# Re-layout of the buffers lent inside w_lo, with the expert-1 weight split moved ahead of the early scatters and the ACT, DVE, Pool and SP schedules adjusted to match

A Trainium2 kernel in raw Bass, reviewed for correctness before it was run.

## The reference

~~~python
import numpy as np
import jax
import jax.numpy as jnp
def _softmax(x, axis=-1):
    return jax.nn.softmax(x, axis=axis)
def _gelu(x):
    return jax.nn.gelu(x, approximate=True)
def _silu(x):
    return jax.nn.silu(x)
def _sigmoid(x):
    return jax.nn.sigmoid(x)
def _layernorm(x, axis=-1, eps=1e-05):
    m = jnp.mean(x, axis=axis, keepdims=True)
    v = jnp.var(x, axis=axis, keepdims=True)
    return (x - m) / jnp.sqrt(v + eps)
def _scatter_add(tgt, idx, src, axis=0):
    return tgt.at[idx].add(src)
def _segment_sum(src, seg, n):
    return jax.ops.segment_sum(src, seg, n)
kernel_name = 'mk_adaln_ffn_d1_seqx_r4_611d1b'
def setup_inputs(seed: int=0):
    np.random.seed(seed)
    _w = jnp.asarray
    def _rec_inputs():
        import jax
        import jax.numpy as jnp
        _rk = jax.random.key(seed)
        x = -7.109e-05 + 0.9999 * jax.random.normal(jax.random.fold_in(_rk, 1), (64, 64, 1024), jnp.float32)
        _lenS = 64 - jax.random.randint(jax.random.fold_in(_rk, 7), (64,), 0, max(1, 64 // 4) + 1, jnp.int32)
        _lenS2 = 64 - jax.random.randint(jax.random.fold_in(_rk, 8), (64,), 0, max(1, 64 // 4) + 1, jnp.int32)
        itok_B_0_15 = jax.random.randint(jax.random.fold_in(_rk, 11), (64,), 0, 16, jnp.int32)
        return (x, itok_B_0_15)
    x, itok_B_0_15 = _rec_inputs()
    def _L0_cond_setup():
        import jax, jax.numpy as jnp
        import numpy as np
        NUM_CONDITIONS = 16
        IN_CH = 64
        OUT_CH = 64
        B = 64
        T = 1024
        key = jax.random.key(seed)
        k_x, k_w, k_c = jax.random.split(key, 3)
        x = jax.random.normal(k_x, (B, IN_CH, T), dtype=jnp.float32)
        bound = float(np.sqrt(6.0 / IN_CH))
        weights = jax.random.uniform(k_w, (NUM_CONDITIONS, IN_CH, OUT_CH), dtype=jnp.float32, minval=-bound, maxval=bound)
        condition = jax.random.randint(k_c, (B,), 0, NUM_CONDITIONS, dtype=jnp.int64)
        return {'x': x, 'weights': weights, 'condition': condition}
    _L0_cond_all = _L0_cond_setup()
    _L0_cond_in = {k: v for k, v in _L0_cond_all.items() if k in ('weights',)}
    del _L0_cond_all
    def _L0_ffn_setup():
        import jax, jax.numpy as jnp
        import numpy as np
        TOP_K = 2
        key = jax.random.key(seed)
        k0, k1, k2 = jax.random.split(key, 3)
        B, S, D, H, E = (4, 512, 1024, 1024, 8)
        sc = 1.0 / np.sqrt(D).astype(np.float32)
        x = jax.random.normal(k0, (B, S, D), dtype=jnp.float32)
        W_gate = jax.random.normal(k1, (D, E), dtype=jnp.float32) * sc
        b_gate = jnp.zeros((E,), dtype=jnp.float32)
        W_e = jax.random.normal(k2, (E, D, H), dtype=jnp.float32) * sc
        b_e = jnp.zeros((E, H), dtype=jnp.float32)
        return {'x': x, 'W_gate': W_gate, 'b_gate': b_gate, 'W_e': W_e, 'b_e': b_e}
    _L0_ffn_all = _L0_ffn_setup()
    _L0_ffn_in = {k: v for k, v in _L0_ffn_all.items() if k in ('W_gate', 'b_gate', 'W_e', 'b_e')}
    del _L0_ffn_all
    return {'x': x, 'itok_B_0_15': itok_B_0_15, 'L0_cond_weights': _L0_cond_in['weights'], 'L0_ffn_W_gate': _L0_ffn_in['W_gate'], 'L0_ffn_b_gate': _L0_ffn_in['b_gate'], 'L0_ffn_W_e': _L0_ffn_in['W_e'], 'L0_ffn_b_e': _L0_ffn_in['b_e']}
def reference(x, itok_B_0_15, L0_cond_weights, L0_ffn_W_gate, L0_ffn_b_gate, L0_ffn_W_e, L0_ffn_b_e):
    import jax
    import jax.numpy as jnp
    def _L0_cond_ref(x, weights, condition):
        import jax, jax.numpy as jnp
        import numpy as np
        NUM_CONDITIONS = 16
        IN_CH = 64
        OUT_CH = 64
        B = 64
        T = 1024
        W = weights[condition]
        return jnp.einsum('bct,bcd->bdt', x, W)
    def _L0_ffn_ref(x, W_gate, b_gate, W_e, b_e):
        import jax, jax.numpy as jnp
        import numpy as np
        TOP_K = 2
        logits = x @ W_gate + b_gate
        _, top_idx = jax.lax.top_k(logits, TOP_K)
        y_all = jax.nn.relu(jnp.einsum('bsd,edh->bseh', x, W_e) + b_e)
        y = jnp.take_along_axis(y_all, top_idx[..., None], axis=2)
        return y.mean(axis=2)
    x = x + _L0_ffn_ref(_L0_cond_ref(x, L0_cond_weights, itok_B_0_15), L0_ffn_W_gate, L0_ffn_b_gate, L0_ffn_W_e, L0_ffn_b_e)
    return x
_drawn_inputs = setup_inputs
def setup_inputs(seed=0):
    import zlib
    import numpy as np
    out = dict(_drawn_inputs(seed))
    spreads = {'L0_ffn_b_gate': (0.0, 0.1), 'L0_ffn_b_e': (0.0, 0.1)}
    factors = {}
    for name, (base, spread) in spreads.items():
        noise = np.random.default_rng([zlib.crc32(name.encode()), seed]).standard_normal(out[name].shape)
        drawn = base * np.exp(spread * noise) if base else spread * noise
        out[name] = jnp.asarray(drawn.astype(out[name].dtype))
    for name, factor in factors.items():
        out[name] = (out[name] * factor).astype(out[name].dtype)
    return out
~~~

## The kernel before

This version passed the check below.

Parts that the change does not touch are left out, as marked.

~~~python
from contextlib import ExitStack
import numpy as np
import concourse.bass as bass
from concourse import mybir
from concourse.alu_op_type import AluOpType as ALU
P = 128
F32, F32R, BF16 = mybir.dt.float32, mybir.dt.float32r, mybir.dt.bfloat16
I32, U32, F16 = mybir.dt.int32, mybir.dt.uint32, mybir.dt.float16
ACTF = mybir.ActivationFunctionType
AX = mybir.AxisListType
BANK = 512
class Chain:
    def __init__(self, eng, sem):
        self.eng, self.sem, self.n = eng, sem, 0
    def __call__(self, ins):
        self.n += 1
        ins.then_inc(self.sem, 1)
        self.eng.wait_ge(self.sem, self.n)
def build(nc, x, itok, cond_w, gate_w, gate_b, exp_w, exp_b, out, y_dram, table):
    B, C, D = x.shape
    NCOND = cond_w.shape[0]
    E, _, H = exp_w.shape
    TOK = B * C
    PAIR = P // C
    KD = D // P
    NH = H // BANK
    NTILE = TOK // P
    G = 4
    NG = NTILE // G
    EARLY = 7
    FIRST = 3
    TPE = TOK // P
    NT = 2 * TOK // P + E - 1 + EARLY
    NL = NT + 7
    COLS = E * TPE
    Q = 4
    R = P // Q
    DQ = D // Q
    NB = D // R
    WARM = 40
    RAW = 4
    HALF = RAW * H
    SURE = 2 * TOK // P
    OS = 4
    x_rows = x.rearrange("b c t -> (b c) t")
    y_parts = y_dram.rearrange("n (q c) -> (n q) c", q=Q)
    w_rows = exp_w.rearrange("e (k p) h -> (e k p) h", p=P)
    with ExitStack() as ctx:
        def sb(name, shape, dt=F32):
            return ctx.enter_context(nc.sbuf_tensor(name, shape, dt))
        def pb(name, shape, dt=F32):
            return ctx.enter_context(nc.psum_tensor(name, shape, dt))
        def sem(name):
            return ctx.enter_context(nc.semaphore(name))
        with ExitStack() as lent:
            def lend(name, shape, dt=F32):
                return lent.enter_context(nc.sbuf_tensor(name, shape, dt))
            lend("w_hi_0", [P, 2 * HALF])
            turned = lend("turned", [P, 2, NB, P])
        w_hi = sb("w_hi", [P, 4 * HALF], F32R)
        with ExitStack() as lent:
            lend("w_lo_0", [P, 2 * HALF])
            wgb = lend("wgb", [P, NB, R])
            wgc = lend("wgc", [P, NB, E])
            LT = lend("LT", [P, P])
            ident = lend("ident", [P, P])
            o_first = lend("o_first", [P, FIRST, D])
            negs = lend("negs", [1, P])
            from_q = lend("from_q", [P, EARLY, Q], U32)
            spread = lend("spread", [P, P])
            spread_a = lend("spread_a", [P, Q, P])
            counts = lend("counts", [P, COLS], F16)
            place_hot = lend("place_hot", [P, 2, Q, P], F16)
            tile_hot = lend("tile_hot", [P, 2, Q, COLS], F16)
        w_lo = sb("w_lo", [P, 4 * HALF], F32R)
        ys = sb("ys", [P, G, D])
        raw = sb("raw", [P, RAW, H])
        rows = sb("rows", [P, G, D])
        a_hi = sb("a_hi", [P, 2, D], F32R)
        a_lo = sb("a_lo", [P, 2, D], F32R)
        bias = sb("bias", [P, 2 * H])
        idx_all = sb("idx_all", [P, Q, COLS], U32)
        idx_row = sb("idx_row", [P, COLS], U32)
        idx_g = sb("idx_g", [P, 2, Q], U32)
        idx_s = sb("idx_s", [P, OS], U32)
        first = sb("first", [P, EARLY], U32)
        first_f = sb("first_f", [P, EARLY])
        first_to = sb("first_to", [P, EARLY], U32)
        behind = sb("behind", [P, EARLY], U32)
        part_q = sb("part_q", [P, 1])
        tile_e = sb("tile_e", [1, NL], I32)
        tile_s = sb("tile_s", [1, NL], I32)
        tile_c = sb("tile_c", [1, NL], I32)
        tiles_n = sb("tiles_n", [1, 1], I32)
        late_n = sb("late_n", [1, 1], I32)
        stack = sb("stack", [P, Q * E])
        toks_i = sb("toks_i", [P, Q * G], I32)
# ... lines 98 to 140 left out
        used = [0]
        def word(n, parts=P):
            at = used[0]
            used[0] += n
            return words[0:parts, at:at + n]
        L2 = word(Q * E).rearrange("p (g e) -> p g e", g=Q)
        eq = word(Q * E).rearrange("p (g e) -> p g e", g=Q)
        oh = word(2 * Q * E).rearrange("p (r g e) -> p r g e", r=2, g=Q)
        picked = word(2 * Q * E).rearrange("p (r g e) -> p r g e", r=2, g=Q)
        ge_at = words[0:1, used[0]:used[0] + NL * (E - 1)]
        cond = word(B, parts=1).bitcast(I32)
        slot_tok, slot_high = ys[:, 0, 0:COLS], ys[:, 0, COLS:2 * COLS]
        slot_src = ys[:, 0, 2 * COLS:3 * COLS].bitcast(U32)
        count_i = bias[:, 0:COLS].bitcast(I32)
        ge = ge_at.rearrange("p (t e) -> p t e", t=NL)
        assert used[0] - B + NL * (E - 1) <= COLS * Q
# ... lines 157 to 184 left out
        s_all, s_over, s_gone = sem("s_all"), sem("s_over"), sem("s_gone")
        s_hi, s_split, s_bias = sem("s_hi"), sem("s_split"), sem("s_bias")
        s_to = sem("s_to")
        s_zt, s_ahi, s_alo, s_mm = sem("s_zt"), sem("s_ahi"), sem("s_alo"), sem("s_mm")
# ... lines 189 to 191 left out
        STORES = range(NTILE - G, NTILE)
        left = range(0, NTILE - G, 2)
        SPLITS = {5: 0, 7: 1, 10: 2, 13: 3, 16: 4, 19: 5, 23: 6, 26: 7}
        GATE = {G * g + 5: g for g in range(NG - 1)}
        UNSTACK = {G * g + 6: g for g in range(NG - 1)}
        RANKS = {G * g + 8: g for g in range(NG - 2)}
        TABLE = {G * g + 9: g for g in range(NG - 2)}
        PART = {G * t + 10: t for t in range(NG - 2)}
        SHARE = {G * t + 11: t for t in range(NG - 2)}
        HIGH = G * G * P
# ... lines 202 to 206 left out
        def out_of(t):
            n, half, m = t
            return o_first[:, n, :] if isinstance(n, int) and n < FIRST else o_sb[m]
        def guard(eng):
            n = eng.value_load(tiles_n[0:1, 0:1], min_val=SURE, max_val=NT)
            def there(t, do):
                with eng.If(n > t):
                    do()
            return there
        def always(t, do):
            do()
        with nc.Block() as block:
            @block.sync
            def _(sp):
                def load(n):
                    sp.dma_start(rows[:, n % G, :], x_rows[n * P:(n + 1) * P, :]).then_inc(s_xin[n % G], 16)
                def store(n):
                    sp.wait_ge(s_xin[n % G], n // G * 16 + 16)
                    sp.dma_start(out[n * P:(n + 1) * P, :], rows[:, n % G, :]).then_inc(s_xout[n % G], 16)
                def load_bias(e):
                    sp.dma_start(bias[:, bass.ds((e % 2) * H, H)],
                                 exp_b[bass.ds(e, 1), :].rearrange("o h -> (o h)").partition_broadcast(P)
                                 ).then_inc(s_bias, 16)
                def load_chunk(e, k):
                    sp.dma_start(raw[:, k % RAW, :], w_rows[bass.ds(e * D + k * P, P), :]).then_inc(s_raw[k % RAW], 16)
                def copy(c):
                    if c >= 2:
                        sp.wait_ge(s_copy[c % 2], c // 2 * 16)
                    at = slice(left[c] * P, (left[c] + 2) * P)
                    sp.dma_start(out[at, :].rearrange("(o r) d -> r o d", o=2),
                                 x_rows[at, :].rearrange("(o r) d -> r o d", o=2)).then_inc(s_copy[c % 2], 16)
                sp.dma_start(cond, itok).then_inc(s_cw, 16)
                for i in range(PAIR):
                    sp.dma_start(cw[C * i:C * (i + 1), :, :], cond_w.rearrange("n c d -> c n d")).then_inc(s_cw, 16)
                for n in range(G):
                    load(n)
                for a in range(Q):
                    sp.dma_start(gb[:, a * E:(a + 1) * E], gate_b.rearrange("(o e) -> o e", o=1)).then_inc(s_gb, 16)
                for n in range(NTILE):
                    if n in STORES:
                        store(n)
                    else:
                        sp.wait_ge(s_y, n + 1)
                        load(n + G)
                copy(0)
                copy(1)
                sp.dma_start(out[TOK:TOK + P, :], x_rows[0:P, :]).then_inc(s_pad, 16)
                sp.wait_ge(s_split, KD)
                load_bias(0)
                for c in range(2, len(left)):
                    copy(c)
                sp.wait_ge(s_alo, EARLY)
                sp.wait_ge(s_bias, 16)
                load_bias(1)
                sp.wait_ge(s_zt, EARLY)
                sp.wait_ge(s_sched, 1)
                sp.wait_ge(s_bd, NTILE * PAIR)
                for k in range(RAW):
                    load_chunk(1, k)
                for t in range(EARLY):
                    sp.wait_ge(s_early[t], 16)
                    sp.sem_inc(s_gone, 1)
                for k in range(RAW, KD):
                    sp.wait_ge(s_split, KD + k - RAW + 1)
                    load_chunk(1, k)
                with sp.Fori(2, E, 1) as e:
                    for k in range(KD):
                        sp.wait_ge(s_split, e * KD + (k - RAW + 1))
                        sp.sem_inc(s_sp, 1)
                        load_chunk(e, k)
                    sp.wait_ge(s_split, e * KD + 1)
                    sp.sem_inc(s_sp, 1)
                    load_bias(e)
                sp.wait_ge(s_bias, 16 * E)
            @block.gpsimd
            def _(pool):
                own = Chain(pool, s_clr)
                own(nc.gpsimd.memset(ident[:, :], 0.0))
                nc.gpsimd.memset(ones, 1.0)
                own(nc.gpsimd.memset(ones_f, 1.0))
                nc.gpsimd.affine_select(out=ident[:, :], in_=ident[:, :], compare_op=ALU.not_equal, fill=1.0,
                                        base=0, pattern=[[-1, P]], channel_multiplier=1)
                own(nc.gpsimd.affine_select(out=before, in_=ones_f, compare_op=ALU.is_gt, fill=0.0,
                                            base=0, pattern=[[1, P]], channel_multiplier=-1))
                nc.gpsimd.iota(rev_i[:, :], pattern=[[-1, E]], base=E, channel_multiplier=0)
                nc.gpsimd.iota(short_i[:, :], pattern=[[0, 1]], base=0, channel_multiplier=1)
                own(nc.gpsimd.iota(it_i, pattern=[[1, NL]], base=0, channel_multiplier=0))
                pool.sem_inc(s_const, 1)
                nc.gpsimd.iota(count_i, pattern=[[1, COLS]], base=0, channel_multiplier=0)
                own(nc.gpsimd.iota(toks_i[:, :], pattern=[[G * P, G], [R, Q]], base=1, channel_multiplier=1))
                pool.sem_inc(s_const, 1)
                own(nc.gpsimd.memset(zero, 0.0))
                pool.dma_start(y_dram[0:1, :], zero).then_inc(s_spare, 16)
                def load_first(k):
                    if k < RAW:
                        pool.wait_ge(s_y, 2 * k + 1)
                    if k == 2:
                        pool.wait_ge(s_const, 3)
                    if k == 3:
                        pool.wait_ge(s_spare, 16)
                    if k >= RAW:
                        pool.wait_ge(s_split, k - RAW + 1)
                    pool.dma_start(chunk[k % RAW], w_rows[k * P:(k + 1) * P, :]).then_inc(s_raw0[k % RAW], 16)
                def split_first(k):
                    pool.wait_ge(s_hi, k + 1)
                    nc.gpsimd.tensor_tensor(w_lo[:, k * H:(k + 1) * H], chunk[k % RAW], w_hi[:, k * H:(k + 1) * H],
                                            ALU.subtract).then_inc(s_split, 1)
                def early(t):
                    if t < 2:
                        pool.wait_ge(s_split, RAW + t + 1)
                    else:
                        pool.wait_ge(s_zt, t - 1)
                    for s in range(G):
                        pool.wait_ge(s_yout[s], 16 * (t + 1))
                    pool.wait_ge(s_from, t + 1)
                    for a in range(Q):
                        pool.indirect_dma_start(
                            out=fetched[t % 2][:, a * DQ:(a + 1) * DQ], out_offset=None,
                            in_=y_parts[0:(1 + (t + 1) * G * P) * Q, :],
                            in_offset=bass.IndirectOffsetOnAxis(ap=from_q[:, t, a:a + 1], axis=0)
                            ).then_inc(s_yx[t % 2], 16)
                def gather(t):
                    n, half, m = t
                    slot = m % 2
                    c = pool.value_load(tile_c[0:1, bass.ds(n, 1)], min_val=0, max_val=COLS - 1)
                    nc.gpsimd.tensor_copy(idx_g[:, slot, :].unsqueeze(2), idx_all[:, :, bass.ds(c, 1)]).then_inc(s_ixg, 1)
                    pool.wait_ge(s_ixg, n - (EARLY - 1))
                    pool.sem_inc(s_step, 1)
                    for a in range(Q):
                        pool.indirect_dma_start(
                            out=rows[:, slot, a * DQ:(a + 1) * DQ], out_offset=None, in_=y_parts[0:(1 + TOK) * Q, :],
                            in_offset=bass.IndirectOffsetOnAxis(ap=idx_g[:, slot, a:a + 1], axis=0)
                            ).then_inc(s_yg[slot], 16)
                def regather(t):
                    pool.wait_ge(s_zt, t[0] - 1)
                    gather(t)
                def scatter_early(t):
                    if t:
                        pool.wait_ge(s_early[t - 1], 16)
                    pool.wait_ge(s_out, t + 1)
                    pool.wait_ge(s_to, 1)
                    pool.indirect_dma_start(
                        out=out, out_offset=bass.IndirectOffsetOnAxis(ap=first_to[:, t:t + 1], axis=0),
                        in_=out_of(tile(0, t)), in_offset=None, compute_op=ALU.add).then_inc(s_early[t], 16)
                def scatter(t):
                    n, half, m = t
                    if isinstance(n, int) and n == EARLY:
                        pool.wait_ge(s_early[EARLY - 1], 16)
                    else:
                        pool.wait_ge(s_add, (n - EARLY) * 16)
                        pool.sem_inc(s_gone, 1)
                    c = pool.value_load(tile_c[0:1, bass.ds(n, 1)], min_val=0, max_val=COLS - 1)
                    nc.gpsimd.tensor_copy(idx_s[:, m:m + 1], idx_row[:, bass.ds(c, 1)]).then_inc(s_ixs, 1)
                    pool.wait_ge(s_ixs, n - (EARLY - 1))
                    pool.wait_ge(s_out, n + 1)
                    pool.sem_inc(s_step, 1)
                    pool.indirect_dma_start(
                        out=out, out_offset=bass.IndirectOffsetOnAxis(ap=idx_s[:, m:m + 1], axis=0),
                        in_=o_sb[m], in_offset=None, compute_op=ALU.add).then_inc(s_add, 16)
                for k in range(RAW):
                    load_first(k)
                for k in range(RAW):
                    split_first(k)
                    load_first(RAW + k)
                split_first(4)
                early(0)
                split_first(5)
                early(1)
                split_first(6)
                split_first(7)
                for t in range(2, EARLY):
                    early(t)
                for s in range(2):
                    pool.wait_ge(s_xout[s], 16 * (len(STORES) // G))
                for s in range(G):
                    pool.wait_ge(s_yout[s], 16 * NG)
                pool.wait_ge(s_idx, 1)
                gather(tile(0, EARLY))
                gather(tile(0, EARLY + 1))
                for j in range(2):
                    pool.wait_ge(s_copy[j], (len(left) + 1 - j) // 2 * 16)
                for s in range(2, G):
                    pool.wait_ge(s_xout[s], 16 * (len(STORES) // G))
                pool.wait_ge(s_pad, 16)
                scatter_early(0)
                regather(tile(0, 9))
                scatter_early(1)
                scatter_early(2)
                scatter_early(3)
                regather(tile(0, 10))
                scatter_early(4)
                regather(tile(0, 11))
                scatter_early(5)
                scatter_early(6)
                pool.wait_ge(s_idx, 2)
                scatter(tile(0, 7))
                with pool.Fori(2, (SURE - 4) // 4, 1) as i:
                    for c in range(4):
                        regather(tile(i, c + 4))
                        scatter(tile(i, c))
                there = guard(pool)
                with pool.Fori((SURE - 4) // 4, (NT + 3) // 4, 1) as i:
                    for c in range(4):
                        there(i * 4 + c + 4, lambda: regather(tile(i, c + 4)))
                        there(i * 4 + c, lambda: scatter(tile(i, c)))
                pool.wait_ge(s_add, pool.value_load(late_n[0:1, 0:1], min_val=SURE - EARLY, max_val=NT - EARLY) * 16)
            @block.tensor
            def _(pe):
                def product(n):
                    for t in range(2):
                        pe.wait_ge(s_xin[(n + t) % G], n // G * 16 + 16)
                    pe.wait_ge(s_bd, (n + 2) * PAIR)
                    if n:
# ... lines 420 to 432 left out
                def gate(g, half):
                    if half == 0:
# ... lines 435 to 438 left out
                        pe.wait_ge(s_turn, g * G + G)
                    for b in range(half * (NB // 2), (half + 1) * (NB // 2)):
                        j = b % Q
                        last = nc.tensor.matmul(psG[j * R:(j + 1) * R, 0:P], wgb[:, b, :], turned[:, g % 2, b, :],
                                                start=(b < Q), stop=(b >= NB - Q), skip_group_check=True,
                                                tile_position=(0, j * R))
                    if half:
                        last.then_inc(s_g, 1)
                def share(t):
                    pe.wait_ge(s_part, t + 1)
                    pe.wait_ge(s_LT, min(t + 2, NG))
                    nc.tensor.matmul(psG[:, from_at], spread[:, :], parted, start=True, stop=True
                                     ).then_inc(s_spread, 1)
# ... lines 452 to 468 left out
                def fill_all():
                    pe.wait_ge(s_over, 1)
                    pe.wait_ge(s_from, EARLY)
                    for a in range(Q):
                        last = nc.tensor.matmul((psG, psX)[a // 2][:, (a % 2) * COLS:(a % 2 + 1) * COLS],
                                                spread_a[:, a, :], slot_tok, start=True, stop=True,
                                                skip_group_check=True)
                    last.then_inc(s_all, 1)
                def ranks(g):
# ... lines 478 to 488 left out
                    nc.tensor.matmul(psR[:, total_at], ones, seen[:, (g + 1) % 2, :], start=True, stop=True
                                     ).then_inc(s_rank, 1)
                def products(t, ps, e, slot, ks=range(KD), hooks={}):
                    n, half, m = t
                    p = m % 2
                    for k in ks:
                        if k in hooks:
                            hooks[k]()
                        if k == RAW:
                            pe.wait_ge(s_split, (e + 1) * KD)
                        for a, ws in ((a_hi, (w_hi, w_lo)), (a_lo, (w_hi,))):
                            for w in ws:
# ... lines 501 to 506 left out
                    if ks[-1] == KD - 1:
                        last.then_inc(s_mm, 1)
                def early_products(t, ks=range(KD), hooks={}):
                    if ks[0] == 0:
                        pe.wait_ge(s_alo, t + 1)
                        pe.wait_ge(s_split, RAW)
                        if t >= 2:
                            pe.wait_ge(s_bo, t - 1)
# ... lines 515 to 517 left out
                def all_products(t):
# ... lines 519 to 521 left out
                    pe.wait_ge(s_alo, n + 1)
                    pe.wait_ge(s_split, e * KD + RAW)
                    pe.wait_ge(s_bo, n - 1)
                    products(t, psO[m % 2], e, slot)
# ... lines 526 to 565 left out
            def _(act):
                for q in range(Q):
                    act.dma_start(wgc[0:R, q * KD:(q + 1) * KD, :],
                                  gate_w.rearrange("(k q i) e -> q i k e", k=KD, q=Q)[q]).then_inc(s_gw, 16)
                act.wait_ge(s_bd0, 1)
                nc.scalar.activation(warm[:, :], warm[:, :], ACTF.Relu)
# ... lines 572 to 581 left out
                def y_out(n):
                    s = n % G
                    act.wait_ge(s_y, n + 1)
                    if n >= G:
                        act.wait_ge(s_yout[s], n // G * 16)
                        act.wait_ge(s_turn, n - G + 1)
                    nc.scalar.copy(ys[:, s, :].rearrange("p (q k j) -> p q k j", q=Q, k=KD),
                                   psO[n % 2][:, :].rearrange("p (k q j) -> p q k j", q=Q, k=KD)).then_inc(s_yc, 1)
                    act.wait_ge(s_yc, n + 1)
                    act.dma_start(y_dram[1 + n * P:1 + (n + 1) * P, :], ys[:, s, :]).then_inc(s_yout[s], 16)
                def logits_out(g):
                    act.wait_ge(s_g, g + 1)
# ... lines 594 to 596 left out
                def split_first(k):
                    act.wait_ge(s_raw0[k % RAW], (k // RAW + 1) * 16)
                    nc.scalar.copy(w_hi[:, k * H:(k + 1) * H], chunk[k % RAW]).then_inc(s_hi, 1)
                def split_hi(h):
                    for k in range(RAW):
                        at = ((h + 2) % 4) * HALF + k * H
                        act.wait_ge(s_raw[k], h * 16 + 16)
                        nc.scalar.copy(w_hi[:, bass.ds(at, H)], raw[:, k, :]).then_inc(s_hi, 1)
# ... lines 605 to 608 left out
                def early_hi(t):
# ... lines 610 to 612 left out
                    nc.scalar.copy(a_hi[:, t % 2, :], early_t).then_inc(s_ahi, 1)
                def parts(t):
                    n, half, m = t
                    act.wait_ge(s_zt, n + 1)
# ... lines 617 to 637 left out
                early_hi(1)
                logits_out(NG - 1)
                relu(tile(0, 0))
                early_hi(2)
# ... lines 642 to 650 left out
                reg = act.alloc_register("split_a")
                act.reg_mov(reg, 0)
                def split_to(target):
                    with act.While(lambda: act.snap(reg) < target):
                        split_hi(act.snap(reg))
                        act.reg_add(reg, reg, 1)
                def needed(n):
                    e = act.value_load(tile_e[0:1, bass.ds(n, 1)], min_val=0, max_val=E - 1)
                    split_to(act.snap(e * 2))
                def ahead(n):
                    to = act.value_load(tile_s[0:1, bass.ds(n, 1)], min_val=0, max_val=2 * E)
                    with act.If(act.snap(reg) < to):
                        split_hi(act.snap(reg))
                        act.reg_add(reg, reg, 1)
                def step(i, c, run):
                    v = i * 4 + c
                    run(v, lambda: parts(tile(i, c)))
                    run(v - 1, lambda: (needed(v - 1), relu(tile(i, c - 1))))
                    run(v, lambda: ahead(v))
                act.wait_ge(s_sched, 1)
                parts(tile(0, EARLY))
                relu(tile(0, EARLY - 1))
                ahead(EARLY)
                with act.Fori(2, SURE // 4, 1) as i:
                    for c in range(4):
                        step(i, c, always)
                there = guard(act)
                with act.Fori(SURE // 4, (NT + 4) // 4, 1) as i:
                    for c in range(4):
                        step(i, c, there)
                split_to(2 * (E - 1))
            @block.vector
            def _(dve):
                own = Chain(dve, s_dve)
                V = nc.vector
                V.memset(warm[:, :], 0.0).then_inc(s_bd0, 1)
                V.memset(wgb[:, :, :], 0.0)
                V.memset(negs[:, :], -1.0)
                own(V.memset(seen[:, :, :], 0.0))
                dve.wait_ge(s_const, 1)
                V.tensor_copy(it_f, it_i)
                own(V.tensor_scalar(short_i[:, :], short_i[:, :], 5, None, ALU.logical_shift_right))
                own(V.tensor_copy(part_q[:, :], short_i[:, :]))
                own(V.tensor_copy(rev[:, :], rev_i[:, :]))
                own(V.tensor_scalar(less, rev[0:1, :].unsqueeze(1).to_broadcast([1, Q, E]), float(TPE * P),
                                    -float(E * TPE * P), ALU.mult, ALU.add))
                own(V.tensor_tensor(stack[:, :], ident[:, 0:R], ident[:, R:2 * R], ALU.add))
                for j in range(2, Q):
                    own(V.tensor_tensor(stack[:, :], stack[:, :], ident[:, j * R:(j + 1) * R], ALU.add))
                own(V.tensor_copy(spread[:, :].rearrange("p (a i) -> p a i", a=Q), stack[:, :].unsqueeze(1).to_broadcast([P, Q, R])))
                own(V.tensor_reduce(quarter, ident[:, :].rearrange("p (a i) -> p a i", a=Q), AX.X, ALU.add))
# ... lines 702 to 708 left out
                own(V.tensor_scalar(toks[:, :], toks[:, :], skip[:, :], None, ALU.add))
                dve.sem_inc(s_const, 1)
                GE = [P, Q, E]
                revb = rev[:, :].unsqueeze(1).to_broadcast(GE)
# ... lines 713 to 719 left out
                def gate_blocks():
                    dve.wait_ge(s_gw, Q * 16)
                    dve.wait_ge(s_gr, (Q - 1) * 16)
                    for a in range(Q):
                        at = slice(a * R, (a + 1) * R)
                        own(V.tensor_copy(wgb[at, :, a * E:(a + 1) * E], wgc[at, :, :]))
                    dve.sem_inc(s_wg, 1)
                def split_lo(h):
                    for k in range(RAW):
                        at = ((h + 2) % 4) * HALF + k * H
                        dve.wait_ge(s_hi, (h + 2) * RAW + (k + 1))
                        V.tensor_tensor(w_lo[:, bass.ds(at, H)], raw[:, k, :], w_hi[:, bass.ds(at, H)],
                                        ALU.subtract).then_inc(s_split, 1)
                def choose(g):
                    dve.wait_ge(s_u, g + 1)
# ... lines 735 to 746 left out
                    own(V.tensor_tensor(seen[:, (g + 1) % 2, :], seen[:, g % 2, :], more[:, :], ALU.add))
                    dve.sem_inc(s_mask, 1)
                def slots(g):
                    dve.wait_ge(s_rank, g + 1)
# ... lines 751 to 772 left out
                def schedule():
# ... lines 774 to 789 left out
                    SH = [1, NL, E - 1]
# ... lines 791 to 817 left out
                def read_all():
                    dve.wait_ge(s_tab, NG)
                    dve.wait_ge(s_yout[0], 16 * NG)
                    own(V.tensor_scalar(slot_high, psT[:, 1, :], 0.0, float(HIGH), ALU.is_gt, ALU.mult))
                    own(V.tensor_tensor(slot_high, slot_high, psT[:, 1, :], ALU.add))
# ... lines 823 to 835 left out
                def finish_early(t):
                    if t >= FIRST and t % OS < 2:
                        dve.wait_ge(s_xout[t % OS + 2], 16 * (len(STORES) // G))
                    elif t >= FIRST:
                        dve.wait_ge(s_yout[t % OS], 16 * NG)
                    finish(tile(0, t), 0)
                def turn_early(t):
# ... lines 843 to 845 left out
                    else:
                        dve.wait_ge(s_split, KD)
                    V.transpose(early_t.rearrange("p (k a i) -> p k a i", k=KD, a=Q),
                                fetched[t % 2].rearrange("p (a k j) -> p k a j", k=KD, a=Q)).then_inc(s_zt, 1)
                def early_lo(t):
                    dve.wait_ge(s_ahi, t + 1)
                    V.tensor_tensor(a_lo[:, t % 2, :], early_t, a_hi[:, t % 2, :], ALU.subtract).then_inc(s_alo, 1)
                def turn_rows(t):
# ... lines 854 to 856 left out
                    V.transpose(ys[:, p, :].rearrange("p (k a i) -> p k a i", k=KD, a=Q),
                                rows[:, p, :].rearrange("p (a k j) -> p k a j", k=KD, a=Q)).then_inc(s_zt, 1)
                def returned(t):
                    dve.wait_ge(s_alo, t[0] - 1)
                    turn_rows(t)
                def parts(t):
                    n, half, m = t
                    p = m % 2
                    dve.wait_ge(s_ahi, n + 1)
                    V.tensor_tensor(a_lo[:, p, :], ys[:, p, :], a_hi[:, p, :], ALU.subtract).then_inc(s_alo, 1)
                def first_out(lo, hi):
                    to_out(first_to[:, lo:hi], first_f[:, lo:hi], first[:, lo:hi], behind[:, lo:hi])
                    dve.sem_inc(s_to, 1)
                for n in range(NTILE):
                    if n in PART:
# ... lines 872 to 881 left out
                    if n == NTILE - 2:
                        turn_early(0)
                        early_lo(0)
                slots(NG - 2)
                turn_early(1)
                early_lo(1)
                choose(NG - 1)
                part(NG - 2)
                finish_early(0)
                slots(NG - 1)
                read_from(NG - 2)
                turn_early(2)
                early_lo(2)
# ... lines 895 to 897 left out
                for h in range(2):
                    own(V.tensor_scalar(idx_all[:, 2 * h:2 * h + 2, :], (psG, psX)[h][:, :].rearrange("p (a c) -> p a c", a=2),
                                        float(Q), part_q[:, :], ALU.mult, ALU.add))
                dve.sem_inc(s_idx, 1)
                finish_early(1)
                turn_early(3)
                early_lo(3)
                finish_early(2)
                to_out(idx_row[:, :], slot_tok, slot_src, slot_high.bitcast(U32))
                dve.sem_inc(s_idx, 1)
                first_out(0, EARLY)
                turn_early(4)
# ... lines 910 to 919 left out
                def split_to(target):
                    with dve.While(lambda: dve.snap(reg) < target):
                        split_lo(dve.snap(reg))
                        dve.reg_add(reg, reg, 1)
                def needed(n):
                    e = dve.value_load(tile_e[0:1, bass.ds(n, 1)], min_val=0, max_val=E - 1)
                    split_to(dve.snap(e * 2))
                    return e
                def ahead(n):
                    to = dve.value_load(tile_s[0:1, bass.ds(n, 1)], min_val=0, max_val=2 * E)
                    with dve.If(dve.snap(reg) < to):
                        split_lo(dve.snap(reg))
                        dve.reg_add(reg, reg, 1)
                def finish_last(t):
                    e = needed(t[0])
                    dve.wait_ge(s_gone, t[0] - (OS - 1))
                    finish(t, e)
                def step(i, c, run):
                    v = i * 4 + c
                    run(v, lambda: parts(tile(i, c)))
                    run(v + 1, lambda: returned(tile(i, c + 1)))
                    run(v - 1, lambda: finish_last(tile(i, c - 1)))
                    run(v, lambda: ahead(v))
                turn_rows(tile(0, EARLY))
                parts(tile(0, EARLY))
                turn_rows(tile(0, EARLY + 1))
                finish_early(EARLY - 1)
                dve.wait_ge(s_gone, FIRST)
                ahead(EARLY)
                with dve.Fori(2, SURE // 4 - 1, 1) as i:
                    for c in range(4):
                        step(i, c, always)
                there = guard(dve)
                with dve.Fori(SURE // 4 - 1, (NT + 4) // 4, 1) as i:
                    for c in range(4):
                        step(i, c, there)
                split_to(2 * (E - 1))
_INS = ["x", "itok_B_0_15", "L0_cond_weights", "L0_ffn_W_gate", "L0_ffn_b_gate", "L0_ffn_W_e", "L0_ffn_b_e"]
def kernel(**inputs):
    import numpy as _np
    import concourse.bacc as _bacc
    from concourse import mybir as _mybir
    from concourse.bass_utils import run_bass_kernel_spmd as _run
    nc = _bacc.Bacc("TRN2", target_bir_lowering=False, num_devices=1)
    arrays, aps = {}, []
    for name in _INS:
        a = _np.ascontiguousarray(inputs[name])
        if name == "itok_B_0_15":
            a = a.reshape(1, -1)
        arrays[f"in_{name}"] = a
        aps.append(nc.dram_tensor(f"in_{name}", a.shape, _mybir.dt.from_np(a.dtype), kind="ExternalInput").ap())
    batches, channels, features = arrays["in_x"].shape
    experts = arrays["in_L0_ffn_W_e"].shape[0]
    tokens = batches * channels
    out = nc.dram_tensor("out", (tokens + P, features), F32, kind="ExternalOutput").ap()
    y_dram = nc.dram_tensor("y_rows", (tokens + P, features), F32).ap()
    table = nc.dram_tensor("slot_table", (experts * tokens, 1), U32).ap()
# ... lines 977 to 980 left out
~~~

## The change

The change lets the first half of expert 1's weights be split before the early scatter-adds have drained. It packs the small lent tables into exactly the third quarter of `w_lo` and gives `o_first` the whole fourth quarter, now four tiles deep. Because the first split no longer touches `o_first`, DVE can drop its wait for the scatters, and SP no longer has to count them into `s_gone`. Pool counts them itself, two gathers move forward, and the ACT and DVE step loops are peeled by one tile.

~~~diff
--- before.py
+++ after.py
@@ -27,9 +27,9 @@
     NTILE = TOK // P
     G = 4
     NG = NTILE // G
     EARLY = 7
-    FIRST = 3
+    FIRST = 4
     TPE = TOK // P
     NT = 2 * TOK // P + E - 1 + EARLY
     NL = NT + 7
     COLS = E * TPE
@@ -63,17 +63,18 @@
             wgb = lend("wgb", [P, NB, R])
             wgc = lend("wgc", [P, NB, E])
             LT = lend("LT", [P, P])
             ident = lend("ident", [P, P])
-            o_first = lend("o_first", [P, FIRST, D])
             negs = lend("negs", [1, P])
-            from_q = lend("from_q", [P, EARLY, Q], U32)
             spread = lend("spread", [P, P])
             spread_a = lend("spread_a", [P, Q, P])
             counts = lend("counts", [P, COLS], F16)
             place_hot = lend("place_hot", [P, 2, Q, P], F16)
             tile_hot = lend("tile_hot", [P, 2, Q, COLS], F16)
+            lend("w_lo_2", [P, HALF - (NB * R + NB * E + 3 * P + P + Q * P + COLS // 2 + Q * P + Q * COLS)])
+            o_first = lend("o_first", [P, FIRST, D])
         w_lo = sb("w_lo", [P, 4 * HALF], F32R)
+        from_q = sb("from_q", [P, EARLY, Q], U32)
         ys = sb("ys", [P, G, D])
         raw = sb("raw", [P, RAW, H])
         rows = sb("rows", [P, G, D])
         a_hi = sb("a_hi", [P, 2, D], F32R)
@@ -260,15 +261,11 @@
                 load_bias(1)
                 sp.wait_ge(s_zt, EARLY)
                 sp.wait_ge(s_sched, 1)
                 sp.wait_ge(s_bd, NTILE * PAIR)
-                for k in range(RAW):
-                    load_chunk(1, k)
-                for t in range(EARLY):
-                    sp.wait_ge(s_early[t], 16)
-                    sp.sem_inc(s_gone, 1)
-                for k in range(RAW, KD):
-                    sp.wait_ge(s_split, KD + k - RAW + 1)
+                for k in range(KD):
+                    if k >= RAW:
+                        sp.wait_ge(s_split, KD + k - RAW + 1)
                     load_chunk(1, k)
                 with sp.Fori(2, E, 1) as e:
                     for k in range(KD):
                         sp.wait_ge(s_split, e * KD + (k - RAW + 1))
@@ -342,8 +339,9 @@
                     gather(t)
                 def scatter_early(t):
                     if t:
                         pool.wait_ge(s_early[t - 1], 16)
+                        pool.sem_inc(s_gone, 1)
                     pool.wait_ge(s_out, t + 1)
                     pool.wait_ge(s_to, 1)
                     pool.indirect_dma_start(
                         out=out, out_offset=bass.IndirectOffsetOnAxis(ap=first_to[:, t:t + 1], axis=0),
@@ -353,9 +351,9 @@
                     if isinstance(n, int) and n == EARLY:
                         pool.wait_ge(s_early[EARLY - 1], 16)
                     else:
                         pool.wait_ge(s_add, (n - EARLY) * 16)
-                        pool.sem_inc(s_gone, 1)
+                    pool.sem_inc(s_gone, 1)
                     c = pool.value_load(tile_c[0:1, bass.ds(n, 1)], min_val=0, max_val=COLS - 1)
                     nc.gpsimd.tensor_copy(idx_s[:, m:m + 1], idx_row[:, bass.ds(c, 1)]).then_inc(s_ixs, 1)
                     pool.wait_ge(s_ixs, n - (EARLY - 1))
                     pool.wait_ge(s_out, n + 1)
@@ -390,13 +388,13 @@
                 pool.wait_ge(s_pad, 16)
                 scatter_early(0)
                 regather(tile(0, 9))
                 scatter_early(1)
+                regather(tile(0, 10))
                 scatter_early(2)
                 scatter_early(3)
-                regather(tile(0, 10))
+                regather(tile(0, 11))
                 scatter_early(4)
-                regather(tile(0, 11))
                 scatter_early(5)
                 scatter_early(6)
                 pool.wait_ge(s_idx, 2)
                 scatter(tile(0, 7))
@@ -668,17 +666,18 @@
                     run(v - 1, lambda: (needed(v - 1), relu(tile(i, c - 1))))
                     run(v, lambda: ahead(v))
                 act.wait_ge(s_sched, 1)
                 parts(tile(0, EARLY))
+                ahead(EARLY)
                 relu(tile(0, EARLY - 1))
-                ahead(EARLY)
-                with act.Fori(2, SURE // 4, 1) as i:
+                step(2, 0, always)
+                with act.Fori(2, SURE // 4 - 1, 1) as i:
                     for c in range(4):
-                        step(i, c, always)
+                        step(i, c + 1, always)
                 there = guard(act)
-                with act.Fori(SURE // 4, (NT + 4) // 4, 1) as i:
+                with act.Fori(SURE // 4 - 1, (NT + 4) // 4, 1) as i:
                     for c in range(4):
-                        step(i, c, there)
+                        step(i, c + 1, there)
                 split_to(2 * (E - 1))
             @block.vector
             def _(dve):
                 own = Chain(dve, s_dve)
@@ -941,19 +940,23 @@
                     run(v - 1, lambda: finish_last(tile(i, c - 1)))
                     run(v, lambda: ahead(v))
                 turn_rows(tile(0, EARLY))
                 parts(tile(0, EARLY))
+                ahead(EARLY)
                 turn_rows(tile(0, EARLY + 1))
                 finish_early(EARLY - 1)
-                dve.wait_ge(s_gone, FIRST)
-                ahead(EARLY)
+                parts(tile(0, EARLY + 1))
+                returned(tile(0, EARLY + 2))
+                dve.wait_ge(s_yout[3], 16 * NG)
+                finish_last(tile(0, EARLY))
+                ahead(EARLY + 1)
                 with dve.Fori(2, SURE // 4 - 1, 1) as i:
                     for c in range(4):
-                        step(i, c, always)
+                        step(i, c + 1, always)
                 there = guard(dve)
                 with dve.Fori(SURE // 4 - 1, (NT + 4) // 4, 1) as i:
                     for c in range(4):
-                        step(i, c, there)
+                        step(i, c + 1, there)
                 split_to(2 * (E - 1))
 _INS = ["x", "itok_B_0_15", "L0_cond_weights", "L0_ffn_W_gate", "L0_ffn_b_gate", "L0_ffn_W_e", "L0_ffn_b_e"]
 def kernel(**inputs):
     import numpy as _np
~~~

## The check

The check is the build for the chip, then a run in the instruction-level simulator with its race detector on. The run must end, and the outputs must be finite and agree with the reference within bounds. The ways it can end:

A. it passes
B. a data race: two accesses to the same memory (SBUF, PSUM or DRAM) that nothing orders, a PSUM bank conflict among them
C. a semaphore race: a wait that different increments can meet, or an increment or clear that is not ordered with a wait and can change what the wait sees
D. deadlock or hang: instructions wait on each other for ever, whether the build finds the cycle, the simulator stops, or the run times out
E. NaN or inf turns up in an output or on the way
F. wrong values: finite, but they differ from the reference by more than the check allows
G. a read of memory that was never written or still holds another tile's data, or an access out of bounds
H. the build refuses the kernel: no space, an operand or instruction that the hardware rules do not allow, or a check of the builder such as low-precision accumulation
I. the chip stops the program with an error

## The review, before the run

**Layout.** The tables in the third quarter take 1024+256+3·128+128+512+128+512+1024 = 3968 words. `w_lo_2` is therefore 128 words, and `o_first` starts at 8192+4096 = 3·HALF. `FIRST`·D = 4096 words fills the last quarter exactly, so nothing spills past `w_lo`. Every lent size is a multiple of 512 bytes, so allocator padding cannot shift it.

**`o_first` against `split_lo`.** `((h + 2) % 4) * HALF` sends half 0 to the third quarter and half 1 to the fourth. `ahead(EARLY)` splits at most one half, from register 0, so it never reaches `o_first`. Half 1 normally comes in `ahead(EARLY + 1)`. That follows `finish_last(tile(0, EARLY))`, which waits `s_gone` ≥ 7−3 = 4, meaning scatters 0..3 are complete.

This is the place that deserves the least trust. `finish_last` calls `needed` before its `s_gone` wait, so `tile_e[7]` ≥ 1 would write half 1 over rows still being scattered. Early tiles read only `y_parts[0:(1 + (t + 1) * G * P) * Q, :]` for t ≤ 6. Expert-0 tokens of the last 512-token group are therefore always left for a late tile. With top-2 of 8 that group is most likely not empty of them, so tile 7 is likely expert 0 and `split_to(0)` does nothing.

**Third-quarter tables against half 0.** PE reads the hot tables, `spread` and `spread_a`. DVE passes `s_tab` ≥ NG in `read_all`. It reads the results of `share` and `fill_all` before building `from_q` and `idx_all`. All of this precedes `turn_rows(tile(0, EARLY))`; the exact waits for `s_spread` and `s_all` are in lines not shown. `from_q` is now outside the area.

**`s_gone` counts.** Pool is now the only incrementer. `scatter_early(1..6)` gives 6, `scatter(7)` gives 7 and `scatter(n)` gives n. These are the same totals as before, so n−3 still means tile n−4 has left its slot.

**Output slots.** Tile 3 moves to `o_first`. Tile 7 is now the first user of `o_sb[3]`, and the added `dve.wait_ge(s_yout[3], 16 * NG)` covers it. Tiles 4..6 keep their waits in `finish_early`.

**Deadlock.**
- DVE's `ahead(7)` needs ACT's `split_hi(0)`, and ACT now runs that before `relu(6)`, which depends on DVE's `finish_early(6)`. The two orders agree.
- SP's chunk loads wait only on `s_zt`, `s_sched`, `s_bd` and `s_split`, none of which needs a later Pool step.
- `regather(9)`, `(10)` and `(11)` need `s_zt` ≥ 8, 9 and 10. DVE supplies these at `turn_rows(7)`, `turn_rows(8)` and `returned(9)`, all before it blocks on `s_gone` ≥ 4.
- Pool then reaches `scatter_early(4)`, waits `s_early[3]` and raises the count to 4.

**Loop trips.** ACT runs v=8 peeled, 9..60 plain and 61..80 guarded, and DVE covers the same range. The highest unguarded index is 61, below `SURE` = 64. The last possible tile, 77, finishes at v=78. Table index 80 is below `NL` = 85.

**Raw slots.** Chunk 4..7 loads still wait `s_split` ≥ 9..12, one per slot that DVE has consumed. Dropping the `s_early` waits loses nothing else, since `scatter(7)` waits `s_early[6]`.

**`w_hi`.** `turned` was last read by the gate matmuls, and ACT passed `logits_out(NG - 1)` before splitting.

**Space.** `from_q` adds 112 bytes per partition to permanent storage. The visible tensors sum to about 206 KiB against the roughly 208 KiB that the Trainium skill's SBUF page gives as usable. Some allocations are not shown, so a small risk remains.

**Numerics.** The arithmetic is unchanged.

Chances: A 0.87, B 0.05, C 0.01, D 0.03, E 0.003, F 0.01, G 0.005, H 0.02, I 0.002.

Forecast: A

## The result

The version passed the check.

## An earlier try

An earlier version of this change failed with a semaphore race:

~~~text
SemaphoreRace: Pool (I-750) increments semaphore 161:s_gone from 7 to 8 and is not ordered after DVE (I-9967)'s wait for it >= 5, which can be met by SP (I-183) (incremented it to 5) and also by this update: on hardware the wait may pass after either.
~~~

From that version to this one:

~~~diff
--- before.py
+++ after.py
@@ -260,21 +260,18 @@
                 sp.wait_ge(s_bias, 16)
                 load_bias(1)
                 sp.wait_ge(s_zt, EARLY)
                 sp.wait_ge(s_sched, 1)
                 sp.wait_ge(s_bd, NTILE * PAIR)
                 for k in range(KD):
                     if k >= RAW:
                         sp.wait_ge(s_split, KD + k - RAW + 1)
                     load_chunk(1, k)
-                for t in range(EARLY):
-                    sp.wait_ge(s_early[t], 16)
-                    sp.sem_inc(s_gone, 1)
                 with sp.Fori(2, E, 1) as e:
                     for k in range(KD):
                         sp.wait_ge(s_split, e * KD + (k - RAW + 1))
                         sp.sem_inc(s_sp, 1)
                         load_chunk(e, k)
                     sp.wait_ge(s_split, e * KD + 1)
                     sp.sem_inc(s_sp, 1)
                     load_bias(e)
                 sp.wait_ge(s_bias, 16 * E)
@@ -337,30 +334,31 @@
                             out=rows[:, slot, a * DQ:(a + 1) * DQ], out_offset=None, in_=y_parts[0:(1 + TOK) * Q, :],
                             in_offset=bass.IndirectOffsetOnAxis(ap=idx_g[:, slot, a:a + 1], axis=0)
                             ).then_inc(s_yg[slot], 16)
                 def regather(t):
                     pool.wait_ge(s_zt, t[0] - 1)
                     gather(t)
                 def scatter_early(t):
                     if t:
                         pool.wait_ge(s_early[t - 1], 16)
+                        pool.sem_inc(s_gone, 1)
                     pool.wait_ge(s_out, t + 1)
                     pool.wait_ge(s_to, 1)
                     pool.indirect_dma_start(
                         out=out, out_offset=bass.IndirectOffsetOnAxis(ap=first_to[:, t:t + 1], axis=0),
                         in_=out_of(tile(0, t)), in_offset=None, compute_op=ALU.add).then_inc(s_early[t], 16)
                 def scatter(t):
                     n, half, m = t
                     if isinstance(n, int) and n == EARLY:
                         pool.wait_ge(s_early[EARLY - 1], 16)
                     else:
                         pool.wait_ge(s_add, (n - EARLY) * 16)
-                        pool.sem_inc(s_gone, 1)
+                    pool.sem_inc(s_gone, 1)
                     c = pool.value_load(tile_c[0:1, bass.ds(n, 1)], min_val=0, max_val=COLS - 1)
                     nc.gpsimd.tensor_copy(idx_s[:, m:m + 1], idx_row[:, bass.ds(c, 1)]).then_inc(s_ixs, 1)
                     pool.wait_ge(s_ixs, n - (EARLY - 1))
                     pool.wait_ge(s_out, n + 1)
                     pool.sem_inc(s_step, 1)
                     pool.indirect_dma_start(
                         out=out, out_offset=bass.IndirectOffsetOnAxis(ap=idx_s[:, m:m + 1], axis=0),
                         in_=o_sb[m], in_offset=None, compute_op=ALU.add).then_inc(s_add, 16)
                 for k in range(RAW):
~~~

## Which parts matter

Each of these was run through the same check:

- the change without its part at lines 264 to 346 (from `for k in range(RAW):`) of the kernel before: failed with a semaphore race ("SemaphoreRace: Pool (I-679) increments semaphore 161:s_gone from 7 to 8 and is not ordered after DVE (I-9950)'s wait for it >= 4, which can be met by SP (I-167) (incremented it to 1), SP (I-169) (incremented it to 2), SP (I-171) (incremented it to 3), SP (I-173) (incremented it to 4) and also by SP (I-167) (incremented it to 1), SP (I-169) (incremented it to 2), SP (I-171) (incremented it to 3) and this update: on hardware the wait may pass after either.")
- the change without its part at lines 357 to 357 (from `pool.sem_inc(s_gone, 1)`) of the kernel before: passed the check
- the change without its part at lines 945 to 955 (from `turn_rows(tile(0, EARLY + 1))`) of the kernel before: deadlocked ("DeadlockException: Deadlock detected! / simulate(): machine quiescent with 6 timeline(s) still parked — deadlock: /   core 0 I-167: parked on SemWait { wait: SyncWait { sync_type: semaphore, id: 163, ant_name: Some("s_split"), wait_mode: sem_ge_imm, wait_value: Some(9), wait_reg: None }, receive_overhead_ns: 0 }")

## Why

**Who increments `s_gone`.** This is the riskiest place, and two failed runs decide it. In the earlier try SP counted tiles 0..6 after all of its `load_chunk(1, k)` calls, and Pool counted from `scatter(8)` on. The totals were the same as now. The kernel before also counted on both engines and passed; there SP counted before its loads of chunks 4..7.

The reported update takes the count from 7 to 8. SP supplies seven, so this is Pool's first increment, in `scatter(8)`. DVE's wait for 5 is `dve.wait_ge(s_gone, t[0] - (OS - 1))` for tile 8. Pool's last wait on `s_out` before that increment is the one for 8 in `scatter(7)`. That orders the increment after tile 7's finish, but not after tile 8's wait. Nor is Pool's increment ordered after SP's increment to 5, so SP or Pool could meet the wait.

With the part at lines 264 to 346 left out, SP counts again and Pool does not count in `scatter_early`. Pool's first increment is then the one in `scatter(tile(0, 7))`, again 7 to 8. It stands before that call's `pool.wait_ge(s_out, n + 1)`, so it is not ordered after the wait for 4 in `finish_last(tile(0, EARLY))`. That is the reported race.

In the passing version every increment is Pool's. They come in Pool's program order, so a given value has one source; each follows Pool's own wait for an earlier scatter, such as `pool.wait_ge(s_early[t - 1], 16)`.

**The extra count in `scatter(7)`.** With the part at line 357 left out the check still passed. The count at `scatter(n)` is then n-1 instead of n, so from tile 10 on DVE waits for one scatter more. The increment is not needed to pass the check; its effect on time was not run.

**`regather(11)` against `returned(9)`.** With the part at lines 945 to 955 left out, DVE has its old order back: `turn_rows(8)`, `finish_early(6)`, `dve.wait_ge(s_gone, FIRST)` with `FIRST` now 4, then `ahead(EARLY)`, and `returned(9)` only in the first step. Pool's order is `scatter_early(3)`, `regather(tile(0, 11))`, `scatter_early(4)`.

By Pool's `regather(11)` the count is 3. That call waits for `s_zt` ≥ 10, and DVE has supplied 9. The fourth count comes in `scatter_early(4)`, behind the regather, and the tenth `s_zt` comes in `returned(9)`, behind DVE's wait. Each waits for the other.

The one printed line fits: SP is parked on `s_split` ≥ 9, which is k = 4 in `KD + k - RAW + 1`, so `split_lo(0)` never ran. The tool text printed does not name the DVE and Pool waits; they come from counting. The passing version puts `returned(tile(0, EARLY + 2))` before `finish_last(tile(0, EARLY))`.

**Layout.** The tables take 3968 words and `w_lo_2` takes 128, so `o_first` starts at 3·HALF. `split_lo(0)` writes the third quarter at `((h + 2) % 4) * HALF` and misses it. `split_lo(1)` writes the fourth; in `ahead(EARLY + 1)` it follows the wait for 4, when scatters 0..3 are complete. A filler that was too short would have put live rows of `o_first` under the first split (not run).

**Not settled.**
- `finish_last` calls `needed` before its wait. If tile 7 belonged to expert 1 or later, half 1 would be written before the early scatters were counted. The argument that it belongs to expert 0 depends on the inputs (not run with others).
- Whether `dve.wait_ge(s_yout[3], 16 * NG)` is needed was not run. Pool already waits for all of `s_yout` before `gather(tile(0, EARLY))`.
- Whether `from_q` had to leave the lent area was not run.

## On a chip

The Trainium skill's DMA page says that an accumulating scatter which repeats an index within one DMA keeps only one addend on trn2, and that accumulates into the same bytes must wait for the earlier one's semaphore. The code keeps the second rule with `s_early` and `s_add`; the pass does not by itself show the first for every routing of tokens. No chip run is shown.

## The review in hindsight

The review was right. Its decisive steps were "Pool is now the only incrementer" and the bullet that sets `regather(9)`, `(10)` and `(11)` against `turn_rows(7)`, `turn_rows(8)` and `returned(9)`, "all before it blocks on `s_gone` ≥ 4". The run without the DVE part deadlocks, and by count exactly that order is what it lacks.

One question was left open. Under `s_gone` the review used "These are the same totals as before" for what n−3 means, and that holds, but totals say nothing about order. The earlier try also had the right totals and failed, because Pool's increment was not ordered after a wait that SP's counts could also meet, nor after SP's increment to 5. Two engines alone do not make the race: the kernel before counted on both and passed. What clears the race is that one engine makes every increment in its program order. The review stated that fact but did not use it to close the ordering question.

The sum of 3968 words and the care over `needed` running before the `s_gone` wait hold up as readings of the code.

## What to carry to other kernels

When a counting semaphore is fed by two engines, right totals are not enough: check for each wait that an increment from the other engine cannot stand in for the intended one, or give the count to a single engine and check that each increment follows that engine's own wait for what it counts. When work is moved earlier on one engine, list what it waits for and check that the supplier issues it before its own next wait for anything that stands behind the moved work on that engine. Here moving `regather(11)` ahead of `scatter_early(4)` required `returned(9)` ahead of the wait for four scatters.
